# A change to a kernel

A Trainium2 kernel in Tile for eight cores. Each change is traced through the code before it is run; then its result is given, and at the end why.

## The inputs

From the reference program:

~~~python
kernel_name = 'mk_conv_preact_d1_conv_nchw256_54c41c'
~~~

The reference program's inputs, by name, type and shape, before any split over the cores:

~~~text
x: bfloat16 [64, 256, 28, 28]
L0_conv_M: bfloat16 [256, 256, 3, 3]
L0_conv_Z: bfloat16 [8, 256, 256, 3, 3]
L0_conv_alpha: bfloat16 [256, 1, 1]
L0_conv_rv: bfloat16 [1, 8]
~~~

## The kernel

This version passes the check below.

~~~python
import numpy as np
from concourse import mybir
from concourse.libnrt import PhysicalAddress, logical_to_physical_core_id
from concourse.replica_groups import get_dma_mask_from_physical
CORES = ("core_a", "core_b", "hbm")
BF = mybir.dt.bfloat16
F32 = mybir.dt.float32
F16 = mybir.dt.float16
ALU = mybir.AluOpType
ACT = mybir.ActivationFunctionType
AX = mybir.AxisListType
GROUPS = [list(range(8))]
SLOTS = 12
GROUP, LAG = 6, 3
ROUNDS = 32
CREDITS = -(-(ROUNDS - SLOTS) // GROUP)
Q = 392
NI = 8
HW = 784
T = 14
W = 28
ORDER = (0, 3, 1, 2)
def input_shard_spec():
    return {
        "x": (CORES, None, None, None),
        "L0_conv_M": (CORES, None, None, None),
        "L0_conv_Z": (None, CORES, None, None, None),
    }
def _tables():
    p = np.arange(128)[:, None]
    c = np.zeros((128, 169), np.float32)
    c[:, :128] = np.where(p // 8 == np.arange(128) // 8, -1.0, 0.0)
    c[:, 128:160] = p % 32 == np.arange(32)
    c[:, 160:168] = p // 32 == np.arange(8) % 3
    c[64:96, 168] = 1.0
    return c
def kernel(tc, ins, outs):
    nc = tc.nc
    x, M, Z = ins["x"], ins["L0_conv_M"], ins["L0_conv_Z"]
    alpha, rv = ins["L0_conv_alpha"], ins["L0_conv_rv"]
    out = outs[0]
    tab_d = nc.inline_tensor(_tables(), name="tables")
    from contextlib import ExitStack
    with ExitStack() as st:
        const = st.enter_context(tc.sbuf_pool(name="const", bufs=1))
        upool = st.enter_context(tc.sbuf_pool(name="u", bufs=3))
        rpool = st.enter_context(tc.sbuf_pool(name="r", bufs=2))
        tmp = st.enter_context(tc.sbuf_pool(name="tmp", bufs=2))
        opool = st.enter_context(tc.sbuf_pool(name="o", bufs=3))
        psum = st.enter_context(tc.psum_pool(name="ps", bufs=4))
        zt = [const.tile([96, 3, 1152], BF, name=f"zt{ic}") for ic in range(2)]
        xt = [const.tile([128, 2, HW], BF, name=f"x{i}") for i in range(NI)]
        tab = const.tile([128, 169], F32, name="tab")
        neg = const.tile([128, 128], BF, name="neg")
        rvb = const.tile([96, 8], BF, name="rvb")
        pk = const.tile([96, 9], F32, name="pk")
        coef = const.tile([96, 3], F32, name="coef")
        rsel = const.tile([96, 3, 32], BF, name="rsel")
        al_b = const.tile([128, 2], BF, name="al_b")
        al = const.tile([128, 2], F32, name="al")
        zero = const.tile([128, 512], BF, name="zero")
        gate = const.tile([1, 2], BF, name="gate")
        sg0 = const.tile([128, 1], BF, name="sg0")
        g1 = const.tile([128, 32, 6], BF, name="g1")
        gsum = const.tile([128, 32, 6], BF, name="gsum")
        wmine = [const.tile([128, 32, 6], BF, name=f"wm{q}") for q in range(4)]
        wall = [const.tile([128, 256, 6], BF, name=f"wall{q}") for q in range(4)]
        slots = [const.tile([128, 7, Q], BF, name=f"slot{k}")
                 for k in range(SLOTS)]
        zf = Z.rearrange("k o i a b -> (k o) (i a b)")
        mf = M.rearrange("o i a b -> o (i a b)")
        def load_x(eng, i):
            eng.dma_start(xt[i][:], x[i].rearrange("(h p) a b -> p h (a b)", p=128))
        st.enter_context(tc.manual_schedule())
        nc.vector.memset(zero[:], 0.0)
        nc.scalar.dma_start(tab[:], tab_d[:])
        for ic in range(2):
            cols = slice(ic * 1152, ic * 1152 + 1152)
            nc.sync.dma_start(zt[ic][:, 0:2, :], zf[0:192, cols].rearrange("(g p) f -> p g f", p=96))
            if ic == 0:
                nc.sync.dma_start(rvb[:], rv[0:1, :].to_broadcast([96, 8]))
            nc.sync.dma_start(zt[ic][0:64, 2, :], zf[192:256, cols])
            nc.sync.dma_start(zt[ic][64:96, 2, :], mf[:, cols])
        for i in range(3):
            load_x(nc.sync, i)
        with nc.allow_non_contiguous_dma(reason="two values per partition"):
            nc.gpsimd.dma_start(al_b[:], alpha.rearrange("(h p) a b -> p (h a b)", p=128))
        cc = st.enter_context(tc.collective(
            replica_groups=GROUPS, shared_outs=[w[:] for w in wall] + [s[:] for s in slots],
            sems=4 + ROUNDS + CREDITS))
        nc.scalar.activation(sg0[:], zero[:, 0:1], ACT.Sign)
        warm = psum.tile([128, 512], F32, name="warm", tag="A")
        for k in range(9):
            nc.tensor.matmul(warm[:], zero[:, 0:128], zero[:], start=True, stop=True)
        nc.vector.tensor_copy(pk[:, 8:9], tab[0:96, 168:169])
        nc.vector.tensor_tensor(pk[:, 0:8], rvb[:], tab[0:96, 160:168], op=ALU.mult)
        nc.vector.tensor_reduce(coef[:], pk[:].rearrange("p (g b) -> p g b", b=3), axis=AX.X, op=ALU.add)
        nc.vector.tensor_tensor(rsel[:], tab[0:96, 128:160].unsqueeze(1).to_broadcast([96, 3, 32]),
                                coef[:].unsqueeze(2).to_broadcast([96, 3, 32]), op=ALU.mult)
        nc.vector.tensor_copy(neg[:], tab[:, 0:128])
        for ic in range(2):
            wps = psum.tile([128, 512], F32, name="wps", tag="B")
            for tap in range(9):
                for g in range(3):
                    nc.tensor.matmul(
                        wps[:, tap * 32:tap * 32 + 32],
                        zt[ic][:, g, tap::9],
                        rsel[:, g, :],
                        start=(g == 0), stop=(g == 2),
                    )
            for ky, dst in ((0, wmine[0]), (2, wmine[3]), (1, g1)):
                nc.scalar.activation(
                    dst[:, :, 3 * ic:3 * ic + 3].rearrange("p j k -> p k j"),
                    wps[:, 96 * ky:96 * ky + 96].rearrange("p (k j) -> p k j", j=32), ACT.Sign)
        def gather(q):
            inc = cc.remote_dma_broadcast_einops(
                wall[q][:].rearrange("p (r j) c -> p r (j c)", r=8),
                wmine[q][:].rearrange("p j c -> p (j c)"),
                remote_sem=cc.sems[q], repeat="R p f -> S p R f")
            cc.wait_inc(cc.sems[q], inc, acquire=[wall[q][:]])
        gather(0)
        gather(3)
        def sums_on_pe(i):
            mps = psum.tile([128, 2, 112], F32, name="mps", tag="A")
            for ic in range(2):
                for c in range(7):
                    nc.tensor.matmul(mps[:, ic, :], neg[:], xt[i][:, ic, c * 112:c * 112 + 112],
                                     start=(c == 0), stop=(c == 6))
            return mps
        def reduced(mps):
            nsum = tmp.tile([128, 2], F32, name="nsum")
            nc.vector.tensor_reduce(nsum[:], mps[:], axis=AX.X, op=ALU.add)
            return nsum
        def sums_on_act(i, ic, part):
            junk = rpool.tile([128, HW], BF, name="junk", tag="junk")
            nc.scalar.activation(junk[:], xt[i][:, ic, :], ACT.Copy, accum_out=part[:, ic:ic + 1])
        def signs(i, r, nsum, ic, rows=slice(0, 28)):
            px = slice(W * rows.start, W * rows.stop)
            nc.scalar.activation(r[:, ic, px], xt[i][:, ic, px], ACT.Sign,
                                 bias=nsum[:, ic:ic + 1], scale=float(8 * HW))
        def new_r():
            return rpool.tile([128, 2, HW], BF, name="r")
        def new_u():
            return upool.tile([128, 2, 4, T, W], BF, name="u")
        def transform(r, u, pos, c=slice(0, 2), t0=0, t1=T):
            rr = r[:].rearrange("p c (t e w) -> p c t e w", t=T, e=2)
            ev, od = rr[:, c, :, 0, :], rr[:, c, :, 1, :]
            if pos == 0:
                a = max(t0, 1)
                nc.vector.tensor_tensor(u[:, c, 0, a:t1], od[:, :, a - 1:t1 - 1], od[:, :, a:t1], op=ALU.subtract)
                if t0 == 0:
                    nc.vector.tensor_scalar(u[:, c, 0, 0], od[:, :, 0], -1.0, None, op0=ALU.mult)
            elif pos == 3:
                b = min(t1, T - 1)
                nc.vector.tensor_tensor(u[:, c, 3, t0:b], ev[:, :, t0 + 1:b + 1], ev[:, :, t0:b], op=ALU.subtract)
                if t1 == T:
                    nc.vector.tensor_scalar(u[:, c, 3, T - 1], ev[:, :, T - 1], -1.0, None, op0=ALU.mult)
            else:
                nc.vector.tensor_tensor(u[:, c, pos, t0:t1], od[:, :, t0:t1], ev[:, :, t0:t1],
                                        op=ALU.add if pos == 1 else ALU.subtract)
        spans = {1: (slice(0, W), slice(0, W)), 0: (slice(1, W), slice(0, W - 1)),
                 2: (slice(0, W - 1), slice(1, W))}
        def banks():
            return (psum.tile([128, 2, 256], F32, name="pa", tag="A"),
                    psum.tile([128, 2, 256], F32, name="pb", tag="B"))
        def conv(step, u, acc, order, part=None):
            i, oh, t0, m = step
            pa, pb = acc
            dst = {1: pa[:, 0], 2: pa[:, 1], 0: pb[:, 0], 3: pb[:, 1]}
            for k, pos in enumerate(order):
                if part is not None and k == len(order) - 1:
                    nc.tensor.matmul(pb[:, 0, 200:202], tab[:, 0:128], part[:], start=True, stop=True)
                out_rows = dst[pos][:, 0:m * W].rearrange("p (t w) -> p t w", t=m)
                n = 0
                for ic in range(2):
                    for kx in (1, 0, 2):
                        so, si = spans[kx]
                        nc.tensor.matmul(
                            out_rows[:, :, so],
                            wall[pos][:, 128 * oh:128 * oh + 128, ic * 3 + kx],
                            u[:, ic, pos, t0:t0 + m, si],
                            start=(n == 0), stop=(n == 5),
                        )
                        n += 1
        def nsum_of(acc):
            nsum = tmp.tile([128, 2], F32, name="nsum")
            nc.vector.tensor_copy(nsum[:], acc[1][:, 0, 200:202])
            return nsum
        def output(step, acc, quick):
            i, oh, t0, m = step
            pa, pb = acc
            f = m * W
            ot = opool.tile([128, Q], BF, name="ot")
            c12 = tmp.tile([128, 2, 196], F16, name="c12")
            nc.scalar.copy(c12[:, :, 0:f], pa[:, :, 0:f])
            sd = tmp.tile([128, 2, 196], F16, name="sd")
            nc.vector.tensor_tensor(sd[:, 0, 0:f], c12[:, 0, 0:f], c12[:, 1, 0:f], op=ALU.add)
            nc.vector.tensor_tensor(sd[:, 1, 0:f], c12[:, 0, 0:f], c12[:, 1, 0:f], op=ALU.subtract)
            t2 = tmp.tile([128, 7, 2, W], F32, name="t2")
            sd_rows = sd[:, :, 0:f].rearrange("p e (t w) -> p e t w", t=m)
            pb_rows = pb[:, :, 0:f].rearrange("p e (t w) -> p e t w", t=m)
            x_px = xt[i][:, oh, 2 * W * t0:2 * W * t0 + 2 * f]
            if quick:
                x_rows = x_px.rearrange("p (t e w) -> p e t w", t=m, e=2)
                ot_rows = ot[:, 0:2 * f].rearrange("p (t e w) -> p e t w", t=m, e=2)
                for k in range(2):
                    nc.vector.scalar_tensor_tensor(
                        t2[:, 0:m, k], sd_rows[:, k], al[:, oh:oh + 1], x_rows[:, k], op0=ALU.mult, op1=ALU.add)
                for k in range(2):
                    nc.vector.scalar_tensor_tensor(
                        ot_rows[:, k], pb_rows[:, k], al[:, oh:oh + 1], t2[:, 0:m, k], op0=ALU.mult, op1=ALU.add)
                return ot
            nc.vector.tensor_tensor(t2[:, 0:m].rearrange("p t e w -> p e t w"), pb_rows, sd_rows, op=ALU.add)
            nc.vector.scalar_tensor_tensor(
                ot[:, 0:2 * f], t2[:, 0:m].rearrange("p t e w -> p (t e w)"), al[:, oh:oh + 1],
                x_px, op0=ALU.mult, op1=ALU.add)
            return ot
        o5 = out.rearrange("(r i) (h p) a b -> i h p r (a b)", r=8, p=128)
        credits, rounds = [], []
        def deliver(step, ot):
            i, oh, t0, m = step
            n = len(rounds)
            rounds.append(None)
            slot = slots[n % SLOTS]
            f = 2 * W * m
            px = slice(2 * W * t0, 2 * W * t0 + f)
            g, first = divmod(n - SLOTS, GROUP)
            if g >= 0 and first == 0:
                cc.wait_inc(cc.sems[4 + ROUNDS + g], credits[g], block_collective=True)
            for arm in tc.SwitchCoreId([mybir.EngineType.Pool, mybir.EngineType.SP], n=256):
                rank = arm.logical % 8
                root = arm.logical - rank
                def phys(r):
                    return logical_to_physical_core_id(root + r, arm.node_id_4, trn_type="TRN2")
                mask = [get_dma_mask_from_physical(phys(r), phys(0)) for r in range(8)]
                if rank:
                    dpa = PhysicalAddress.from_phys(phys(0), node_id=arm.node_id_4)
                    cc.remote_dma(slot[:, rank - 1, 0:f], ot[:, 0:f], remote_sem=cc.sems[4 + n],
                                  pid=dpa.pnc, routing_id=dpa.rid, dma_engine_mask=mask[rank])
                    if 0 < n < 4:
                        nc.sync.dma_start(gate[:], ot[0:1, 0:2])
                        load_x(nc.sync, 4 + n)
                else:
                    if n == 0:
                        for k in range(5, NI):
                            load_x(nc.gpsimd, k)
                    nc.sync.dma_start(o5[i, oh, :, 0, px], ot[:, 0:f])
                    cc.wait_inc(cc.sems[4 + n], sum(bin(m).count("1") for m in mask[1:]), acquire=[slot[:]])
                    nc.sync.dma_start(o5[i, oh, :, 1:8, px], slot[:, :, 0:f])
            g, left = divmod(n - LAG - GROUP + 1, GROUP)
            if left == 0 and 0 <= g < CREDITS:
                free = [slots[k % SLOTS][:] for k in range(GROUP * g, GROUP * g + GROUP)]
                credit = cc.remote_sem_update_broadcast(cc.sems[4 + ROUNDS + g], release=free)
                credits.append(credit.ins.remote_sem_inc())
        steps = [(i, oh, t0, 7) for i in range(NI) for t0 in (0, 7) for oh in range(2)]
        acc, rs, us, parts, nsums = {}, {}, {}, {}, {}
        def start(s):
            acc[s] = banks()
            conv(steps[s], us[steps[s][0]], acc[s], (1, 2, 0, 3), parts.get(s))
        i_of = lambda s: steps[s][0]
        def finish(s):
            deliver(steps[s], output(steps[s], acc[s], i_of(s) == NI - 1))
        before, behind = {}, {}
        total_at = {}
        def at(table, s, *what):
            table.setdefault(s, []).append(what)
        for j in range(2, NI):
            b = 4 * j
            total_at[j] = max(b - 8, 2)
            for ic in range(2):
                at(before, max(b - 10 + ic, 1), "sum", j, ic)
                at(behind, max(b - 8 + ic, 2 + ic), "sign", j, ic)
            for k, pos in enumerate((1, 2, 0, 3)):
                at(behind, max(b - 5 + k, 3 + k), "u", j, pos)
        sums = {}
        def prepare(what, j, k):
            if what == "sum":
                if k == 0:
                    sums[j] = tmp.tile([128, 2], F32, name="part")
                sums_on_act(j, k, sums[j])
                if k == 1:
                    parts[total_at[j]] = sums[j]
            elif what == "sign":
                if k == 0:
                    rs[j] = new_r()
                signs(j, rs[j], nsums[j], k)
            else:
                if j not in us:
                    us[j] = new_u()
                transform(rs[j], us[j], k)
        m0, m1 = sums_on_pe(0), sums_on_pe(1)
        nc.vector.tensor_tensor(gsum[:], wmine[0][:], wmine[3][:], op=ALU.add)
        nc.vector.tensor_tensor(gsum[:], gsum[:], g1[:], op=ALU.add)
        nc.vector.tensor_scalar(wmine[1][:], gsum[:], 0.5, None, op0=ALU.mult)
        gather(1)
        n0 = reduced(m0)
        nc.vector.tensor_tensor(wmine[2][:], wmine[1][:], g1[:], op=ALU.subtract)
        gather(2)
        rs[0], us[0], rs[1], us[1] = new_r(), new_u(), new_r(), new_u()
        for ic in range(2):
            signs(0, rs[0], n0, ic, slice(0, 16))
            transform(rs[0], us[0], 0, slice(ic, ic + 1), 0, 7)
        for pos in (3, 1, 2):
            transform(rs[0], us[0], pos, t1=7)
        n1 = reduced(m1)
        for ic in range(2):
            signs(0, rs[0], n0, ic, slice(16, 28))
        for i in (3, 4):
            load_x(nc.scalar, i)
        nc.vector.tensor_copy(al[:], al_b[:])
        for ic in range(2):
            signs(1, rs[1], n1, ic)
        acc[0], acc[1] = banks(), banks()
        for s, order in ((0, (0, 3)), (1, (0, 3)), (0, (1, 2)), (1, (1, 2))):
            conv(steps[s], us[0], acc[s], order)
        for s in range(len(steps)):
            for one in before.get(s, ()):
                prepare(*one)
            if s == 0:
                for pos in ORDER:
                    transform(rs[0], us[0], pos, t0=7)
            if 1 < s + 1 < len(steps):
                start(s + 1)
            for j, at_step in total_at.items():
                if at_step == s:
                    nsums[j] = nsum_of(acc[s])
            finish(s)
            if s in (0, 1):
                for pos in (1, 2) if s == 0 else (0, 3):
                    transform(rs[1], us[1], pos)
            for one in behind.get(s, ()):
                prepare(*one)
~~~

## The check

Each version is built for the chip and then run in the instruction-level simulator with its race detector on. The run must end, and the outputs must be finite and agree with the reference within bounds. A version can fail by a data race, a semaphore race, a deadlock, NaN or inf, wrong values, a read of memory that it has not written, or a refusal by the build. The simulator fills memory that was never written with NaN and refuses most reads of bytes that still belong to an earlier tile. Tile gives a tile its slot at its first write; tiles of one tag take their slots in the order in which the code first writes them, while other ready work may be reordered; a deadlock over slots is found when the kernel is built.

## Change 1, to the kernel above

~~~diff
--- before.py
+++ after.py
@@ -14,12 +14,13 @@
 GROUP, LAG = 6, 3
 ROUNDS = 32
 CREDITS = -(-(ROUNDS - SLOTS) // GROUP)
-Q = 392
+Q = 448
 NI = 8
 HW = 784
 T = 14
 W = 28
 ORDER = (0, 3, 1, 2)
+BIG = 4
 def input_shard_spec():
     return {
         "x": (CORES, None, None, None),
@@ -46,6 +47,7 @@
         upool = st.enter_context(tc.sbuf_pool(name="u", bufs=3))
         rpool = st.enter_context(tc.sbuf_pool(name="r", bufs=2))
         tmp = st.enter_context(tc.sbuf_pool(name="tmp", bufs=2))
+        once = st.enter_context(tc.sbuf_pool(name="once", bufs=1))
         opool = st.enter_context(tc.sbuf_pool(name="o", bufs=3))
         psum = st.enter_context(tc.psum_pool(name="ps", bufs=4))
         zt = [const.tile([96, 3, 1152], BF, name=f"zt{ic}") for ic in range(2)]
@@ -65,6 +67,11 @@
         gsum = const.tile([128, 32, 6], BF, name="gsum")
         wmine = [const.tile([128, 32, 6], BF, name=f"wm{q}") for q in range(4)]
         wall = [const.tile([128, 256, 6], BF, name=f"wall{q}") for q in range(4)]
+        wbig = {p: const.tile([128, 256, 6], BF, name=f"wbig{p}") for p in (3, 4)}
+        wtmp = [const.tile([128, 256, 6], BF, name=f"wtmp{k}") for k in range(2)]
+        ubig = const.tile([128, 2, 6, 7, W], BF, name="ubig")
+        r4 = const.tile([128, 2, HW], BF, name="r4")
+        al24 = const.tile([128, 2], F32, name="al24")
         slots = [const.tile([128, 7, Q], BF, name=f"slot{k}")
                  for k in range(SLOTS)]
         zf = Z.rearrange("k o i a b -> (k o) (i a b)")
@@ -158,6 +165,38 @@
             else:
                 nc.vector.tensor_tensor(u[:, c, pos, t0:t1], od[:, :, t0:t1], ev[:, :, t0:t1],
                                         op=ALU.add if pos == 1 else ALU.subtract)
+        def big_weights():
+            g, e = wtmp
+            for h in range(2):
+                o = slice(128 * h, 128 * h + 128)
+                yield lambda o=o: nc.vector.tensor_scalar(e[:, o], wall[3][:, o], 4.0, None, op0=ALU.mult)
+                yield lambda o=o: nc.gpsimd.tensor_tensor(g[:, o], wall[1][:, o], wall[2][:, o], op=ALU.subtract)
+                yield lambda o=o: nc.gpsimd.tensor_tensor(e[:, o], e[:, o], wall[0][:, o], op=ALU.add)
+                yield lambda o=o: nc.vector.tensor_scalar(g[:, o], g[:, o], 2.0, None, op0=ALU.mult)
+                yield lambda o=o: nc.gpsimd.tensor_tensor(wbig[3][:, o], e[:, o], g[:, o], op=ALU.add)
+                yield lambda o=o: nc.gpsimd.tensor_tensor(wbig[4][:, o], e[:, o], g[:, o], op=ALU.subtract)
+        def big_rows(r):
+            def rows(v):
+                v = v[:].rearrange("p c (t e w) -> p c t e w", t=7, e=4)
+                return (v[:, :, :, e, :] for e in range(4))
+            d1, d2, d3, d4 = rows(r)
+            f1, f2, f3, f4 = rows(r4)
+            u = [ubig[:, :, p] for p in range(6)]
+            s12, s34, q12, q43, a, b, c, f, h = (const.tile([128, 2, 7, W], BF, name=f"big{k}")[:] for k in range(9))
+            def tt(o, x0, x1, op):
+                return lambda: nc.gpsimd.tensor_tensor(o, x0, x1, op=op)
+            def scale(o, x0, k):
+                return lambda: nc.vector.tensor_scalar(o, x0, k, None, op0=ALU.mult)
+            add, sub = ALU.add, ALU.subtract
+            return [
+                scale(r4[:], r[:], 4.0),
+                tt(s12, f1, f2, add), tt(s34, d3, d4, add), tt(u[1], s34, s12, sub),
+                tt(q12, f1, f2, sub), tt(q43, d4, d3, sub), tt(u[2], q12, q43, add),
+                tt(a, d4, d2, sub), tt(b, d3, d1, sub), scale(b, b, 2.0), tt(u[3], a, b, add), tt(u[4], a, b, sub),
+                scale(c[:, :, 0], f2[:, :, 0], -1.0), tt(c[:, :, 1:7], f4[:, :, 0:6], f2[:, :, 1:7], sub), tt(u[0], c, a, add),
+                scale(f[:, :, 6], d3[:, :, 6], -1.0), tt(f[:, :, 0:6], d1[:, :, 1:7], d3[:, :, 0:6], sub),
+                tt(h, f1, f3, sub), tt(u[5], f, h, add),
+            ]
         spans = {1: (slice(0, W), slice(0, W)), 0: (slice(1, W), slice(0, W - 1)),
                  2: (slice(0, W - 1), slice(1, W))}
         def banks():
@@ -165,8 +204,13 @@
                     psum.tile([128, 2, 256], F32, name="pb", tag="B"))
         def conv(step, u, acc, order, part=None):
             i, oh, t0, m = step
-            pa, pb = acc
+            pa, pb = acc[:2]
             dst = {1: pa[:, 0], 2: pa[:, 1], 0: pb[:, 0], 3: pb[:, 1]}
+            weights = wall
+            if i == BIG:
+                pc = acc[2]
+                dst = {1: pa[:, 0], 2: pa[:, 1], 3: pc[:, 0], 4: pc[:, 1], 0: pb[:, 0], 5: pb[:, 1]}
+                weights = {0: wall[0], 1: wall[1], 2: wall[2], 3: wbig[3], 4: wbig[4], 5: wall[3]}
             for k, pos in enumerate(order):
                 if part is not None and k == len(order) - 1:
                     nc.tensor.matmul(pb[:, 0, 200:202], tab[:, 0:128], part[:], start=True, stop=True)
@@ -177,7 +221,7 @@
                         so, si = spans[kx]
                         nc.tensor.matmul(
                             out_rows[:, :, so],
-                            wall[pos][:, 128 * oh:128 * oh + 128, ic * 3 + kx],
+                            weights[pos][:, 128 * oh:128 * oh + 128, ic * 3 + kx],
                             u[:, ic, pos, t0:t0 + m, si],
                             start=(n == 0), stop=(n == 5),
                         )
@@ -215,15 +259,41 @@
                 ot[:, 0:2 * f], t2[:, 0:m].rearrange("p t e w -> p (t e w)"), al[:, oh:oh + 1],
                 x_px, op0=ALU.mult, op1=ALU.add)
             return ot
+        def output_big(step, acc):
+            i, oh, _, _ = step
+            pa, pb, pc = acc
+            c = tmp.tile([128, 2, 2, 196], F32, name="cbig")
+            nc.scalar.mul(c[:, 0], pa[:, :, 0:196], -8.0)
+            nc.scalar.copy(c[:, 1], pc[:, :, 0:196])
+            S = once.tile([128, 2, 196], F32, name="sbig")
+            D = once.tile([128, 2, 196], F32, name="dbig")
+            nc.vector.tensor_tensor(D[:], c[:, :, 0], c[:, :, 1], op=ALU.subtract)
+            nc.vector.tensor_tensor(S[:], c[:, :, 0], c[:, :, 1], op=ALU.add)
+            y = once.tile([128, 7, 4, W], F32, name="ybig")
+            e = [y[:, :, k] for k in range(4)]
+            def rows(v):
+                return v.rearrange("p (t w) -> p t w", t=7)
+            def stt(o, x0, k, x1):
+                nc.vector.scalar_tensor_tensor(o, rows(x0), k, x1, op0=ALU.mult, op1=ALU.add)
+            stt(e[1], D[:, 1], 2.0, rows(D[:, 0]))
+            stt(e[2], S[:, 1], 4.0, rows(S[:, 0]))
+            stt(e[3], D[:, 1], 8.0, rows(D[:, 0]))
+            nc.vector.tensor_tensor(e[0], rows(S[:, 0]), rows(S[:, 1]), op=ALU.add)
+            stt(e[0], pb[:, 0, 0:196], 6.0, e[0])
+            stt(e[3], pb[:, 1, 0:196], 24.0, e[3])
+            for px in (slice(0, 448), slice(448, HW)):
+                ot = opool.tile([128, Q], BF, name="ot")
+                nc.vector.scalar_tensor_tensor(
+                    ot[:, 0:px.stop - px.start], y[:].rearrange("p t e w -> p (t e w)")[:, px], al24[:, oh:oh + 1],
+                    xt[i][:, oh, px], op0=ALU.mult, op1=ALU.add)
+                deliver(i, oh, px, ot)
         o5 = out.rearrange("(r i) (h p) a b -> i h p r (a b)", r=8, p=128)
         credits, rounds = [], []
-        def deliver(step, ot):
-            i, oh, t0, m = step
+        def deliver(i, oh, px, ot):
             n = len(rounds)
             rounds.append(None)
             slot = slots[n % SLOTS]
-            f = 2 * W * m
-            px = slice(2 * W * t0, 2 * W * t0 + f)
+            f = px.stop - px.start
             g, first = divmod(n - SLOTS, GROUP)
             if g >= 0 and first == 0:
                 cc.wait_inc(cc.sems[4 + ROUNDS + g], credits[g], block_collective=True)
@@ -252,27 +322,43 @@
                 free = [slots[k % SLOTS][:] for k in range(GROUP * g, GROUP * g + GROUP)]
                 credit = cc.remote_sem_update_broadcast(cc.sems[4 + ROUNDS + g], release=free)
                 credits.append(credit.ins.remote_sem_inc())
-        steps = [(i, oh, t0, 7) for i in range(NI) for t0 in (0, 7) for oh in range(2)]
+        steps = [(i, oh, t0, 7) for i in range(NI) for t0 in ((0,) if i == BIG else (0, 7)) for oh in range(2)]
+        first = [next(s for s in range(len(steps)) if steps[s][0] == i) for i in range(NI)]
         acc, rs, us, parts, nsums = {}, {}, {}, {}, {}
         def start(s):
             acc[s] = banks()
-            conv(steps[s], us[steps[s][0]], acc[s], (1, 2, 0, 3), parts.get(s))
+            if i_of(s) == BIG:
+                acc[s] += (psum.tile([128, 2, 256], F32, name="pc", tag="A"),)
+                conv(steps[s], ubig, acc[s], (1, 2, 3, 4, 0, 5), parts.get(s))
+            else:
+                conv(steps[s], us[i_of(s)], acc[s], (1, 2, 0, 3), parts.get(s))
         i_of = lambda s: steps[s][0]
         def finish(s):
-            deliver(steps[s], output(steps[s], acc[s], i_of(s) == NI - 1))
+            if i_of(s) == BIG:
+                output_big(steps[s], acc[s])
+                return
+            i, oh, t0, m = steps[s]
+            px = slice(2 * W * t0, 2 * W * (t0 + m))
+            deliver(i, oh, px, output(steps[s], acc[s], i == NI - 1))
         before, behind = {}, {}
         total_at = {}
         def at(table, s, *what):
             table.setdefault(s, []).append(what)
         for j in range(2, NI):
-            b = 4 * j
+            b = first[j]
             total_at[j] = max(b - 8, 2)
             for ic in range(2):
                 at(before, max(b - 10 + ic, 1), "sum", j, ic)
                 at(behind, max(b - 8 + ic, 2 + ic), "sign", j, ic)
+            if j == BIG:
+                for k in range(19):
+                    at(behind, b - 7 + k // 4, "rows", j, k)
+                for k in range(12):
+                    at(behind, 2 + k // 2, "weights", j, k)
+                continue
             for k, pos in enumerate((1, 2, 0, 3)):
                 at(behind, max(b - 5 + k, 3 + k), "u", j, pos)
-        sums = {}
+        sums, many = {}, {}
         def prepare(what, j, k):
             if what == "sum":
                 if k == 0:
@@ -284,6 +370,14 @@
                 if k == 0:
                     rs[j] = new_r()
                 signs(j, rs[j], nsums[j], k)
+            elif what == "weights":
+                if k == 0:
+                    many[what] = list(big_weights())
+                many[what][k]()
+            elif what == "rows":
+                if k == 0:
+                    many[what] = big_rows(rs[j])
+                many[what][k]()
             else:
                 if j not in us:
                     us[j] = new_u()
@@ -308,6 +402,7 @@
         for i in (3, 4):
             load_x(nc.scalar, i)
         nc.vector.tensor_copy(al[:], al_b[:])
+        nc.vector.tensor_scalar(al24[:], al[:], 1.0 / 24, None, op0=ALU.mult)
         for ic in range(2):
             signs(1, rs[1], n1, ic)
         acc[0], acc[1] = banks(), banks()
~~~

### Trace

1. Hunks in order.
 - `Q` goes from 392 to 448, which sets the width of `slots` and `ot`. `BIG = 4` is added.
 - Pool `once` (bufs=1) is added.
 - New const tiles: `wbig`, `wtmp`, `ubig`, `r4`, `al24`.
 - `big_weights` and `big_rows` return closures on VectorE and GpSimd. `big_rows` makes nine more const tiles.
 - `conv` gains six positions and a third bank `pc`, tag "A".
 - `output_big` delivers 448 and 336 pixels per step.
 - `deliver` takes `(i, oh, px, ot)`.
 - `steps` shrinks to 30, and `first` replaces `4 * j`.
 - The preparation tables and `prepare` gain "rows" and "weights". `al24` is written after `al`.

2. Space, per partition in bytes.
 - Const, old tiles: zt 13824, xt 25088, small tables and `zero` 2230, g1/gsum/wmine 2304, wall 12288. That is 55734.
 - Slots are 12·7·448·2 = 75264, giving 130998.
 - New const: wbig 6144, wtmp 6144, ubig 4704, r4 3136, al24 8, big0..8 9·784 = 7056. That gives 158190.
 - u is 3·6272 = 18816; r with junk is 2·4704 = 9408; tmp is 2·(8+8+784+784+1568+3136) = 12576; once is 1568+1568+3136 = 6272; o is 3·896 = 2688. The total is 207950.
 - Padding to 32 bytes adds about 530, for about 208480. The Trainium skill's SBUF page gives 224 KiB less 16 KiB of scratch, about 208 KiB. About 4.5 KiB is left, so the tiles fit, though closely.

3. PSUM. Tags A and B hold four one-bank slots each, eight banks. Does `pc` starve tag A?
 - At s=15, `start(16)` takes pa16 and pc16 while pa15 is live: three.
 - At s=16, `start(17)` needs pa17 and pc17. They take the slots of pa14 and pa15, whose readers in `finish(14)` and `finish(15)` are already issued.
 - At s=17, pa18 takes pa16's slot, read in `finish(16)`.
 - First-write order is pa then pc, from `(1, 2, 3, 4, 0, 5)`. No cycle arises.

4. Accumulation bits. In `pc`, position 3 runs six matmuls to its end before position 4 starts; pb has 0 and then 5. The PSUM page warns about two groups open at once in a bank. The total matmul at `pb[:, 0, 200:202]` comes between finished groups. No group is interrupted.

5. Rounds. There are 28 ordinary steps, one round each, and 2 BIG steps of 2 rounds: 32 = `ROUNDS`, so `sems=4 + ROUNDS + CREDITS` still holds. Step 16 gives n=16, 17, step 17 gives 18, 19, and step 18 gives 20.
 - The credit for g is issued at n=6g+8 and waited on at n=6g+12: 8→12, 14→18, 20→24, 26→30.
 - At n=18 the credit from n=14 frees rounds 6..11, and slot 18%12 = 6 is among them.
 - Inside `deliver`, `first` is a local from `divmod` and does not touch the list `first`.

6. Slot width. Ordinary rounds write and read `0:f` with f=392; BIG rounds use 448 or 336. The root reads `slot[:, :, 0:f]`, exactly the f columns that each rank sent, as px is the same on every core. The unwritten tail is not read.

7. Preparation tables with first = 0,4,8,12,16,18,22,26.
 - `total_at`: 2,4,8,10,14,18, all distinct, none a BIG step.
 - Sums for j=4 run at 6, 7 before `start(8)` at s=7; j=5 at 8, 9 before `start(10)`; j=7 at 16, 17 before `start(18)`. In each, `prepare` of `before` precedes `start`.
 - Signs for j=4 run at 8, 9. The first "rows" closure is at 16-7 = 9, inserted after the sign, so `scale(r4[:], r[:], 4.0)` reads both halves written.
 - Rows end at 9+18//4 = 13; `start(16)` runs at s=15. Weights run at 2..7.

8. Is an r slot retaken too early?
 - rs[5] at step 10 replaces rs[3], whose last u read is also at step 10 (12-5+3). j=3 is inserted before j=5, so the read is first.
 - rs[6] at 14 replaces rs[4], read through 13. rs[7] at 18 replaces rs[5], read through 16.
 - u: us[5] at 13 replaces us[1], last used at step 7; us[6] at 17 replaces us[2]; us[7] at 21 replaces us[3]. Ready times 16, 20, 24 precede starts at 17, 21, 25. No reader comes late.

9. Arithmetic of the weights. wall1 = (w0+w1+w2)/2 and wall2 = wall1 - w1. Then g = 2(wall1-wall2) = 2·w1 and e = 4·w2+w0. So wbig3 = w0+2w1+4w2 and wbig4 = w0-2w1+4w2, integers up to 7, exact in bf16. The lambdas bind `o=o`; twelve are yielded, matching `range(12)`.

10. Arithmetic of the rows. d1..d4 are rows 4t..4t+3.
 - u1 = d3+d4-4(d1+d2); u2 = 4(d1-d2)+d4-d3; u3 and u4 are (d4-d2) ± 2(d3-d1).
 - u0 = 4·d4[t-1]-4·d2+(d4-d2), with t=0 giving -4·d2 as c; u5 = d1[t+1]-d3+4(d1-d3), with t=6 giving -d3 for f.
 - These are the six F(4,3) rows with zero padding. Values are at most 10. The list has 1+3+3+5+3+2+2 = 19 closures, matching `range(19)`.

11. Output, times 24. m1 and m2 are -4(w0±w1+w2), which is -8·wall1 and -8·wall2: `nc.scalar.mul(c[:, 0], pa[...], -8.0)`. m3 and m4 have factor 1, m0 has 6, m5 has 24. `c[:, :, 0] - c[:, :, 1]` yields D = (m1-m2, m3-m4). e1 = D0+2D1, e2 = S0+4S1, e3 = D0+8D1+24·pb1, e0 = S0+S1+6·pb0. All correct, and `al24` divides by 24. The y layout (t, e, w) matches rows 4t+e of `xt`.

12. Legality. GpSimd operands are all SBUF, so the PSUM ban is respected. The `stt` calls on pb take one PSUM input. Operands have at most three free dimensions and start at partition 0. `pc` has 2 KiB. In-place updates cover identical addresses.

13. GpSimd order. The new operations share the Pool queue with sends and credit waits. Could a Pool wait depend on a later Pool operation? Credit waits at n=12, 18, 24, 30 need rounds at least seven earlier, whose sends stand earlier on each queue. Root waits for round n need other cores' sends, which need no later root work. Same-engine read-after-write between Q7 cores goes partition to partition, and Tile supplies the waits. `wall` is read after gathers carrying `acquire=[wall[q][:]]`. This closes without a cycle.

14. Weighing. No fault was found. The riskiest new access is the retaken tag-A slot for pc17, closed by `finish(15)` preceding `start(17)`. The remaining doubt is the SBUF margin of about 4.5 KiB if something unseen takes space. The forecast is that the version will pass.

Verdict before the run: it passes the check (chance of passing: 83 in 100).

### Result

The version passed the check.

## Why change 1 passed

A near version read memory that it had not written, or went out of bounds:

~~~text
concourse.bass_interp.WorkerFailure: Worker process crashed during simulation: 2 (exit code 1), 3 (exit code 1), 4 (exit code 1), 5 (exit code 1), 6 (exit code 1), 7 (exit code 1), 8 (exit code 1)
Worker 2 raised RuntimeError: Attempt to read data for sbuf tensor ubig_150 (id: 41) accessed memory that's uninitialized
(The other workers' errors are in this exception's `raised`, and on stderr.)
~~~

From that version to this one:

~~~diff
--- before.py
+++ after.py
@@ -353,5 +353,5 @@
             if j == BIG:
                 for k in range(19):
-                    at(behind, b - 7 + k // 3, "rows", j, k)
+                    at(behind, b - 7 + k // 4, "rows", j, k)
                 for k in range(12):
                     at(behind, 2 + k // 2, "weights", j, k)
~~~

The place that broke in the near version was the `ubig` write schedule. `first[4]` is 16, so closure k of `big_rows` runs behind step `b - 7 + k // 4`, that is 9 + k//4. The last, k = 18, is `tt(u[5], f, h, add)` at step 13.

The reader, `start(16)`, is issued inside the s = 15 pass, and there `start(s + 1)` precedes the `behind` loop. Everything behind step 14 or earlier is therefore traced before it.

With `k // 3` the last closure lands at 9 + 6 = 15, behind the step that already issued `conv(steps[16], ubig, ...)`. The message reports a read of `ubig_150` that is uninitialized. It names no position; position 5 is likely, since k = 15 to 17 run at step 14 and only k = 18 comes late, while positions 0 to 4 are written by k = 14.

The deciding rule comes from the code's order and the message: Tile orders a read only after writes traced before it, and the simulator refuses most reads of memory not written, this one by `conv` among them.

On a chip. No chip run of this version is shown, and a pass in the simulator leaves that open.

The trace in hindsight. Step 7 decided it: "Rows end at 9+18//4 = 13", against `start(16)` at s = 15. The pass settles the step 2 doubt for the build: the sum of 207950 bytes, about 208480 with padding, against about 208 KiB, fits. It also leaves no tag-A slot deadlock from `pc`, as step 3 worked out. Step 14 ranked that slot as riskiest, although the near failure sat in the row schedule, which step 7 had closed.

To carry over. When work is spread over steps by a divided index, compute the last index's step and compare it with the step that issues the first reader, counting whether that reader is issued before or after the spread work within a step.
